# A change to a kernel

A Trainium2 kernel in Tile. Each change is traced through the code before it is run; then its result is given, and at the end why.

## The inputs

From the reference program:

~~~python
kernel_name = 'mk_adj_preln_d4_adj_64_70db6f'
~~~

The reference program's inputs, by name, type and shape:

~~~text
x: float32 [4096, 64]
adj: float32 [4096, 4096]
L0_gnn_intent_embeds: float32 [4096, 32]
L0_gnn_W_sp: float32 [6, 64, 32]
L0_gnn_a_sp: float32 [6, 64]
L0_gnn_W_int: float32 [2, 64, 32]
L0_gnn_a_int: float32 [2, 64]
L0_gnn_W_out: float32 [256, 64]
L0_gnn_a_out: float32 [128]
L1_gnn_r: float32 [1]
L1_gnn_w_att: float32 [128, 1]
L1_gnn_b_att: float32 [1]
L2_gnn_W: float32 [128, 64]
L2_gnn_b: float32 [64]
L3_gnn_weight: float32 [64, 64]
L3_gnn_bias: float32 [64]
~~~

## The kernel

This version passes the check below. Parts that the changes do not touch are left out, as marked.

~~~python
import math
from itertools import zip_longest
from contextlib import ExitStack, contextmanager
import concourse.bass as bass
import concourse.tile as tile
from concourse import bass_isa, mybir
from concourse.masks import make_identity
from concourse._compat import with_exitstack
F32 = mybir.dt.float32
BF16 = mybir.dt.bfloat16
F16 = mybir.dt.float16
F8 = mybir.dt.float8e4
I32 = mybir.dt.int32
# ... lines 14 to 19 left out
PSUM = bass.MemoryType.PSUM
DRAM = bass.MemoryType.DRAM
RMAX = bass_isa.ReduceOp.max
P = 128
N = 4096
NB = N // P
D = 64
G = 512
NG = N // G
GB = G // P
JT = 4
NQ = NB // JT
ALPHA = 0.2
LN_EPS = 1e-5
# ... lines 34 to 41 left out
ONE_EXP = float(1 << 23)
LMAX = 400.0
DIST_S = float(1 << 13)
A_MAX = float(D)
DIST_K = 0.55
DIST_B = 3.0
DIST_MAX = 0.75
F_SQ = -0.03703006834951923
# ... lines 50 to 57 stand in the diff
SHIFT_Z = 40.0
VAL = float(1 << 14)
LO = float(1 << 11)
# ... lines 61 to 64 left out
def general_kernel(
    ctx: ExitStack,
# ... lines 67 to 84 left out
):
    nc = tc.nc
    NH, F, O = W_sp.shape[0] + W_int.shape[0], W_sp.shape[1], W_sp.shape[2]
    HS = W_sp.shape[0]
    HI = W_int.shape[0]
    DI = intentT.shape[0]
# ... lines 91 to 93 left out
    D1 = D + 1
    cpool = ctx.enter_context(tc.tile_pool(name="const", bufs=1))
    npool = ctx.enter_context(tc.tile_pool(name="nodes", bufs=1))
    spool = ctx.enter_context(tc.tile_pool(name="small", bufs=2))
# ... lines 98 to 106 left out
    eps_t = const(LN_EPS, "eps_t")
# ... lines 108 to 125 left out
    def layernorm_relu():
        with tc.tile_pool(name="ln", bufs=1) as wide:
            layernorm_relu_in(wide)
    def layernorm_relu_in(wide):
# ... lines 130 to 135 left out
        var = small("ln_var")
        nc.vector.tensor_reduce(var, sq, AX.X, ALU.add)
        nc.scalar.activation(var, var, AF.Sqrt, bias=eps_t, scale=1.0 / D)
# ... lines 139 to 142 left out
        ps = pool.tile([P, G], F32, name="tr", tag="misc")
# ... lines 144 to 147 left out
        ps = pool.tile([P, G], F32, name="row", tag="misc")
# ... lines 149 to 156 left out
        st = pool.tile([width, G], F32, name="sums", tag="sums", bufs=2)
        nc.scalar.copy(st, acc)
        ps = ps_pool.tile([P, GB, width], F32, name="sumsT", tag="misc")
# ... lines 160 to 212 left out
        nc.scalar.activation(dst, t, AF.Exp, scale=1.0 - ALPHA)
    with ExitStack() as l0:
# ... lines 215 to 235 left out
        with ExitStack() as ha:
            hp = ha.enter_context(tc.tile_pool(name="heads", bufs=1))
            work = ha.enter_context(tc.tile_pool(name="hwork", bufs=2))
            ps_acc = ha.enter_context(tc.tile_pool(name="ps_acc", bufs=6, space=PSUM))
# ... lines 240 to 293 left out
            f2 = hp.tile([P, NB, NH], F32, name="f2")
# ... lines 295 to 319 left out
            for g in range(NG):
# ... lines 321 to 331 left out
                accs = [
# ... lines 333 to 350 left out
                for b in range(GB):
                    pt = ps.tile([P, NH // 2, P], F32, name="pairsT", tag="misc")
# ... lines 353 to 388 left out
        with ExitStack() as oa:
            hp = oa.enter_context(tc.tile_pool(name="outatt", bufs=1))
            work = oa.enter_context(tc.tile_pool(name="owork", bufs=2))
            ps_acc = oa.enter_context(tc.tile_pool(name="ps_oacc", bufs=2, space=PSUM))
# ... lines 393 to 422 left out
    with ExitStack() as l1:
        lp = l1.enter_context(tc.tile_pool(name="l1", bufs=1))
        wide = l1.enter_context(tc.tile_pool(name="l1wide", bufs=2))
        work = l1.enter_context(tc.tile_pool(name="l1work", bufs=3))
        ps_acc = l1.enter_context(tc.tile_pool(name="ps_vacc", bufs=2, space=PSUM))
        ps_dist = l1.enter_context(tc.tile_pool(name="ps_dist", bufs=2, space=PSUM))
        ps = l1.enter_context(tc.tile_pool(name="ps_l1", bufs=2, space=PSUM))
# ... lines 430 to 478 left out
        nc.scalar.activation(la, zn, AF.Ln, bias=one_t, scale=1.0)
# ... lines 480 to 483 left out
        left = dot(h, wab[:, 0:1, :].to_broadcast([P, NB, D]), "left")
# ... lines 485 to 488 left out
        XQ = lp.tile([P, NB, D1], F32, name="XQ")
# ... lines 490 to 494 left out
        for dst, scale, fill in (
            (XA, 1.0, lambda t: (nc.vector.memset(t[:, :, D], 1.0),
                                 nc.vector.tensor_copy(t[:, :, D + 1], a))),
            (LDn, m2c, lambda t: (nc.vector.memset(t[:, :, D], 1.0),
                                  nc.vector.tensor_scalar(t[:, :, D + 1], a, c2, None, ALU.mult))),
            (LDs, -2.0, lambda t: (nc.vector.tensor_copy(t[:, :, D], a),
# ... lines 501 to 513 left out
        VQ = lp.tile([P, NB, D1], F32, name="VQ")
# ... lines 515 to 580 left out
        un = norm_of(dot(u, u, "uu"), "un")
        nc.vector.tensor_scalar(un, un, sqc, None, ALU.mult)
        arg = small("arg")
# ... lines 584 to 611 left out
    with ExitStack() as l2:
        lp = l2.enter_context(tc.tile_pool(name="l2", bufs=1))
        work = l2.enter_context(tc.tile_pool(name="l2work", bufs=2))
        ps_acc = l2.enter_context(tc.tile_pool(name="ps_nacc", bufs=2, space=PSUM))
        ps = l2.enter_context(tc.tile_pool(name="ps_l2", bufs=3, space=PSUM))
# ... lines 617 to 664 left out
    with ExitStack() as l3:
        lp = l3.enter_context(tc.tile_pool(name="l3", bufs=1))
        work = l3.enter_context(tc.tile_pool(name="l3work", bufs=3))
        ps_acc = l3.enter_context(tc.tile_pool(name="ps_sacc", bufs=2, space=PSUM))
        ps = l3.enter_context(tc.tile_pool(name="ps_l3", bufs=2, space=PSUM))
# ... lines 670 to 684 left out
        after = lp.tile([P, P], BF16, name="after")
# ... lines 686 to 702 left out
        for g in range(NG):
            acc = ps_acc.tile([D, G], F32, name="sacc", tag="sacc")
            later = None
            for q in reversed(range(NQ)):
# ... lines 707 to 709 left out
                for t in reversed(range(JT)):
# ... lines 711 to 717 left out
                    if j > 0:
                        now = work.tile([P, G], BF16, name="later", tag="later")
# ... lines 720 to 723 left out
                        later = now
# ... lines 725 to 769 left out
):
    nc = tc.nc
    NH, F, O = W_sp.shape[0] + W_int.shape[0], W_sp.shape[1], W_sp.shape[2]
    HS = W_sp.shape[0]
    HI = W_int.shape[0]
    DI = intentT.shape[0]
# ... lines 776 to 778 left out
    D1 = D + 1
    fpool = top.enter_context(tc.tile_pool(name="flag", bufs=1))
    again = fpool.tile([P, 1], I32, name="again")
    ctx = ExitStack()
    cpool = ctx.enter_context(tc.tile_pool(name="const", bufs=1))
    npool = ctx.enter_context(tc.tile_pool(name="nodes", bufs=1))
    spool = ctx.enter_context(tc.tile_pool(name="small", bufs=2))
# ... lines 786 to 792 left out
    def const(value, name):
        t = consts[:, len(const_names) : len(const_names) + 1]
        const_names.append(name)
        nc.vector.memset(t, value)
        return t
    eps_t = const(LN_EPS, "eps_t")
# ... lines 799 to 804 left out
    x = npool.tile([P, NB, D], F32, name="x")
    halves = [slice(b, b + NB // 2) for b in range(0, NB, NB // 2)]
    def load_x(form="(b p) f -> p b f"):
        for bs in halves:
# ... lines 809 to 815 stand in the diff
            t,
            adjT[q * JT * P : (q + 1) * JT * P, g * G : (g + 1) * G].rearrange(
# ... lines 818 to 822 left out
    def in_order():
# ... lines 824 to 826 left out
        start = next(k for k in reversed(range(len(traced))) if traced[k] is mark) + 1
# ... lines 828 to 840 left out
    def over(col, width):
        return col.unsqueeze(2).to_broadcast([P, col.shape[1], width])
    def load_rows(pool, c):
        raw = pool.tile([P, HW], F32, name="raw", tag="raw", bufs=2)
        nc.sync.dma_start(raw, adjT[c % NB * P : (c % NB + 1) * P, c // NB * HW : (c // NB + 1) * HW])
        return raw
    def check_rows(raw, at):
        nc.vector.scalar_tensor_tensor(
            raw, raw, 0.0, raw, ALU.is_gt, ALU.not_equal, accum_out=bad[:, at : at + 1]
# ... lines 850 to 859 stand in the diff
        nc.vector.tensor_reduce(mean, x[:, bs], AX.X, ALU.add)
        yield False
        nc.vector.tensor_scalar(mean, mean, 1.0 / D, None, ALU.mult)
        nc.vector.tensor_tensor(hb, x[:, bs], over(mean, D), ALU.subtract)
        yield False
        sq = wide.tile([P, nb, D], F32, name="ln_sq", tag=tag)
        if act:
            nc.scalar.activation(sq, hb, AF.Square)
        else:
            nc.vector.tensor_tensor(sq, hb, hb, ALU.mult)
# ... lines 870 to 878 stand in the diff
        with ExitStack() as ln:
            wide = pool or ln.enter_context(tc.tile_pool(name="ln", bufs=2))
            for bs in halves:
                for _ in norm_steps(bs, wide, tag, act=pool is None):
                    pass
    def transpose_to(dst, src, cols, pool, engine_copy):
        ps = pool.tile([P, G], F32, name="tr", tag="misc")
        for b, s in enumerate(src):
            nc.tensor.transpose(ps[:cols, b * P : (b + 1) * P], s, ident)
        engine_copy(dst, ps[:cols, : len(src) * P])
    def row_of(cols, pool):
        ps = pool.tile([P, G], F32, name="row", tag="misc")
# ... lines 891 to 897 left out
    def by_node(acc, width, pool, ps_pool):
        st = pool.tile([width, G], F32, name="sums", tag="sums", bufs=2)
        nc.scalar.copy(st, acc)
        ps = ps_pool.tile([P, GB, width], F32, name="sumsT", tag="misc")
# ... lines 902 to 914 left out
    with ExitStack() as l0:
# ... lines 916 to 1007 left out
        later = [[(mask_d[q][1].bitcast(F8), edges_of(q, 1))] for q in range(NQ)]
# ... lines 1009 to 1029 left out
        def staggered(*streams):
            live, left = [], list(streams)
# ... lines 1032 to 1092 left out
        def value_part(hd, yb, yc, bs, src, s, pz):
            nc.vector.tensor_tensor(pz, src, over(fz[:, s, bs, hd], O), ALU.mult)
            yield 1
            if s == 0 and hd >= HS:
                parts = [yb[:, c, bs] for c in range(3)]
# ... lines 1098 to 1117 left out
        def factor_parts(i, fs):
            nc.vector.tensor_scalar(fs, fz[:, i], VAL, None, ALU.mult)
            yield 1
            parts = [fd[:, :, :, 3 * i + c] for c in range(3)]
# ... lines 1122 to 1126 left out
        with ExitStack() as pa:
            hp = pa.enter_context(tc.tile_pool(name="prep", bufs=1))
# ... lines 1129 to 1165 left out
            rows = spool.tile([P, 1], F32, name="rows")
# ... lines 1167 to 1172 left out
            now = value_tiles()
# ... lines 1174 to 1261 left out
        with ExitStack() as ha:
            hp = ha.enter_context(tc.tile_pool(name="heads", bufs=2))
# ... lines 1264 to 1266 left out
            ps_acc = ha.enter_context(tc.tile_pool(name="ps_acc", bufs=1, space=PSUM))
# ... lines 1268 to 1291 left out
            for hf in range(2):
# ... lines 1293 to 1301 left out
                for hd in range(NH):
# ... lines 1303 to 1321 left out
                    if hf == 0 and hd + 1 < NH:
# ... lines 1323 to 1325 left out
                        now = value_tiles()
                        coming = value_steps(hd + 1, *now, zt, free[2])
                    elif hf == 0 or hd + 1 < NH:
                        now = value_tiles()
# ... lines 1330 to 1340 left out
                    parts = [(accB, yb[:, c]) for c in range(3)]
                    if spatial:
                        parts = [(a, yb[:, c].bitcast(F16)) for c, a in enumerate((accB, accL))]
# ... lines 1344 to 1445 left out
                        pf = ps.tile([P, GB, NS, NH], F32, name="pf", tag="misc")
# ... lines 1447 to 1481 left out
                    def finish_unit(hf=hf, hd=hd, ev=ev, fme=fme):
# ... lines 1483 to 1487 left out
                            pt = ps.tile([P, GB, NS, O], F32, name="pt", tag="misc")
# ... lines 1489 to 1507 left out
                        pt = by_block(2)
# ... lines 1509 to 1555 left out
        lq = ctx.enter_context(tc.tile_pool(name="l1", bufs=1))
# ... lines 1557 to 1583 left out
        a, pc, pm, pinv, pabs, left, nrb = (
            lq.tile([P, NB], F32, name=n) for n in ("a", "pc", "pm", "pinv", "pabs", "left", "nrb")
        )
        XQ = who[:, :, 0:D1]
        XA_all, LD_all = (lq.tile([P, N], F32, name=n) for n in ("XAf", "LDf"))
# ... lines 1589 to 1598 left out
        def layer1_nodes(bs, work, aug):
            n = bs.stop - bs.start
            yield from norm_steps(bs, work, "fat")
            hb = h[:, bs]
            def fat(name):
                return work.tile([P, n, D], F32, name=name, tag="fat")
# ... lines 1605 to 1669 left out
        def layer1_sides(bs, ps, aug):
            for b0 in range(bs.start, bs.stop, OB):
                sides = (XC, C_XL, P), (LC, C_XH, P), (XH, C_XH2, KA), (LH, C_XH3, KA)
                for i, (dst, c, cols) in enumerate(sides):
                    pt = ps.tile([P, OB * P], F16, name="trd", tag="misc")
# ... lines 1675 to 1681 left out
        def layer1_scores(work, ps):
            parts = work.tile([P, 3, NB], F32, name="parts", bufs=1)
# ... lines 1684 to 1692 left out
            pt = ps.tile([3 * NB, P], F32, name="ppt", tag="misc")
            nc.tensor.transpose(pt, parts.rearrange("p c b -> p (c b)"), ident)
            rows = work.tile([3 * NB, P], BF16, name="prows", bufs=1)
# ... lines 1696 to 1700 left out
        NK = HO2 // G
        OB = HO2 // P
        with ExitStack() as ob:
            hp = ob.enter_context(tc.tile_pool(name="outatt", bufs=1))
            work = ob.enter_context(tc.tile_pool(name="owork", bufs=2))
            ps_acc = ob.enter_context(tc.tile_pool(name="ps_oacc", bufs=6, space=PSUM))
# ... lines 1707 to 1745 left out
            with in_order():
# ... lines 1747 to 1768 left out
                def parts(g, i):
# ... lines 1770 to 1827 left out
            def finish_unit(u, evs):
# ... lines 1829 to 1849 left out
                for k in range(NK):
# ... lines 1851 to 1867 left out
                    b0 = u * OB + k * GB
# ... lines 1869 to 1871 left out
            for u in range(4):
                us = slice(u * HO2, (u + 1) * HO2)
                hs = slice((u % 2) * HO2, (u % 2 + 1) * HO2)
# ... lines 1875 to 1879 left out
                for q in range(NQ):
# ... lines 1881 to 1888 left out
                    for t in range(0, JT, 2):
# ... lines 1890 to 1901 left out
                        for acc, Y, E in products:
                            for i in range(2):
                                for k in range(NK):
                                    sums = nc.tensor.matmul(
# ... lines 1906 to 1929 left out
                    if q == 0 and pending:
                        finish_unit(*pending)
                        beside = layer1_nodes(slice((u - 1) * OB, u * OB), work, aug)
# ... lines 1933 to 1946 left out
                for k in range(NK):
# ... lines 1948 to 1956 left out
                    evs.append(ev)
                pending = (u, evs)
            with behind(sums.ins):
                layer1_sides(slice(0, NB - OB), ps, aug)
            finish_unit(*pending)
            for _ in layer1_nodes(slice(NB - OB, NB), work, aug):
                pass
            layer1_sides(slice(NB - OB, NB), ps, aug)
# ... lines 1965 to 1974 left out
    nc.vector.scalar_tensor_tensor(tmp, left, -1.0, left, ALU.mult, ALU.max)
# ... lines 1976 to 1990 left out
    nc.vector.tensor_scalar(w2_, wall[:, 4:5], LMAX, None, ALU.is_gt)
    nc.vector.tensor_tensor(w1, w1, w2_, ALU.add)
# ... lines 1993 to 1999 stand in the diff
        nc.vector.tensor_scalar(rb, nrb, -1.0, None, ALU.mult)
        noid = fp.tile([P, P], BF16, name="noid")
# ... lines 2002 to 2004 left out
            nc.gpsimd.memset(one3[r : r + 3, :], 1.0)
        work = es.enter_context(tc.tile_pool(name="pfwork", bufs=2))
# ... lines 2007 to 2013 stand in the diff
            ps_l = ss.enter_context(tc.tile_pool(name="ps_l", bufs=2, space=PSUM))
            ps_f = ss.enter_context(tc.tile_pool(name="ps_f", bufs=2, space=PSUM))
            ps_a = ss.enter_context(tc.tile_pool(name="ps_a", bufs=1, space=PSUM))
            def ways(gi, gj):
                return [(gj, gi)] if gi == gj else [(gj, gi), (gi, gj)]
            def load_edges(gi, gj):
                for src, tgt in ways(gi, gj):
# ... lines 2021 to 2025 left out
            def score_pair(src, tgt, b0):
                if b0 == 0:
# ... lines 2028 to 2030 left out
                for b in range(b0, b0 + 2):
# ... lines 2032 to 2035 left out
                    pls.append(pl)
                for k, pl in enumerate(pls):
                    rs = slice(k * O, (k + 1) * O)
                    nc.tensor.matmul(
                        pl, lhsT=one3[rs], rhs=MOV[rs, grp(tgt)], start=False, stop=True
                    )
                for k, pl in enumerate(pls):
                    j = src * GB + b0 + k
                    nc.scalar.activation(
                        sg[:, b0 + k, :], pl, AF.Sigmoid, bias=rb[:, j : j + 1], scale=1.0
                    )
            def distance(gi, gj, b):
                if b == 0:
                    far[gi, gj] = work.tile([P, GB, G], F32, name="yt", tag="yt", bufs=3)
                js = slice((gj * GB + b) * P, (gj * GB + b + 1) * P)
# ... lines 2051 to 2053 left out
                nc.scalar.activation(
# ... lines 2055 to 2057 left out
                    bias=nb_t,
# ... lines 2059 to 2078 left out
            def turn(gi, gj, t0):
                F_, v = far[gi, gj], sig[gi, gj]
                for t in range(t0, t0 + 2):
                    pf = ps_f.tile([P, G], F32, name="pf", tag="pf")
# ... lines 2083 to 2086 left out
                    nc.vector.scalar_tensor_tensor(
                        v[:, t, :], pf, F_K3, v[:, t, :], ALU.add, ALU.mult
                    )
            def add_up(acc, low, row, src, w, start, stop):
                cols, r, n = (slice(0, D), low, D) if row is None else (slice(D1 - 32, D1), row, 32)
                nc.tensor.matmul(
                    acc[r : r + n, :], lhsT=XQ[:, src, cols], rhs=w, start=start, stop=stop
                )
            def sums(gi, gj, t0):
                if t0 == 0:
                    if gj == 0:
                        accs[gi] = ps_a.tile([P, G], F32, name="acci", tag="acci")
                    accs["j"] = ps_a.tile([P, G], F32, name="accj", tag="accj")
                acci, accj, w = accs[gi], accs["j"], sig[gj, gi]
                if gi == gj:
                    j = gj * GB + t0
                    last = t0 + 2 == GB
                    add_up(accj, 0, None, j, w[:, t0], t0 == 0, last)
                    add_up(acci, D, None, j + 1, w[:, t0 + 1], gi == 0 and t0 == 0, last)
                    return
                v = sig[gi, gj]
                for c in range(t0, t0 + 2):
                    add_up(accj, 0, None, gi * GB + c, v[:, c], c == 0, c == GB - 1)
                    add_up(acci, D, None, gj * GB + c, w[:, c], gj == 0 and c == 0, False)
            def last_column(gi, gj, t0):
                acci, accj, w = accs[gi], accs["j"], sig[gj, gi]
                if gi == gj:
                    for b in range(GB) if t0 else ():
                        j = gj * GB + b
                        r = b // 2 * 32
                        if b % 2:
                            add_up(acci, 0, r, j, w[:, b], gi == 0, True)
                        else:
                            add_up(accj, 0, D + r, j, w[:, b], True, True)
                    return
                v = sig[gi, gj]
                for k in range(2):
                    c = t0 + k
# ... lines 2125 to 2142 stand in the diff
            with in_order():
                for n in range(-2, len(jobs) + 1):
                    done, now, soon, later = (job(n + k) for k in range(-1, 3))
                    if later and n + 2 > 0:
                        load_edges(*later)
                    for s in range(4):
# ... lines 2149 to 2153 left out
                        if s % 2 == 0 and now and now[0] != now[1]:
                            turn(*now, s)
                        if s % 2 and now:
                            sums(*now, s - 1)
                        if s == 2 and now:
                            last_column(*now, 0)
                        if later:
# ... lines 2161 to 2175 stand in the diff
            return wide.tile([P, n], F32, name=name, tag=name)
# ... lines 2177 to 2183 stand in the diff
                    pt[:, b, :], lhsT=VT[:, c : c + P], rhs=fold_v, start=True, stop=True
                )
            gs = slice(g * GB, (g + 1) * GB)
            nc.vector.tensor_tensor(VQ[:, gs, :], pt, over(pabs[:, gs], D1), ALU.mult)
            yield False
        t = fat("xv")
# ... lines 2190 to 2195 left out
        nc.vector.scalar_tensor_tensor(g, xu, m2c, VQ[:, bs, D], ALU.mult, ALU.add)
        nc.vector.tensor_tensor(g, g, pinv[:, bs], ALU.mult)
        t = fat("xg")
        nc.vector.tensor_tensor(t, hb, over(g, D), ALU.mult)
        yield False
        nc.vector.tensor_tensor(V, V, t, ALU.subtract)
        t = fat("vv")
# ... lines 2203 to 2205 left out
        nc.vector.tensor_tensor(xu, xu, g, ALU.subtract)
        nc.vector.tensor_tensor(xu, xu, f[:, bs], ALU.mult)
        uu, un, arg = scal("uu"), scal("un"), scal("arg")
# ... lines 2209 to 2219 stand in the diff
        nc.vector.tensor_tensor(uu, uu, arg, ALU.mult)
        nc.vector.tensor_tensor(xu, xu, arg, ALU.mult)
        num, den, one2, pp = scal("mnum"), scal("mden"), scal("one2"), scal("pp")
        nc.vector.tensor_scalar(one2, xu, p2c, 1.0, ALU.mult, ALU.add)
        nc.vector.tensor_tensor(den, ac2[:, bs], uu, ALU.mult)
        nc.vector.tensor_tensor(den, den, one2, ALU.add)
        nc.vector.tensor_scalar(den, den, MIN_NORM, None, ALU.max)
        nc.vector.scalar_tensor_tensor(pp, xu, 2.0, ab, ALU.mult, ALU.add)
# ... lines 2228 to 2239 stand in the diff
        nc.vector.tensor_tensor(V, V, over(arg, D), ALU.mult)
        yield False
        t = fat("xn")
        nc.vector.tensor_tensor(t, hb, over(num, D), ALU.mult)
        yield False
        nc.vector.tensor_tensor(V, V, t, ALU.add)
# ... lines 2246 to 2257 stand in the diff
        nc.vector.tensor_reduce(qsel, ids, AX.X, ALU.add)
        bsel = cp.tile([P, NB], F32, name="bsel")
        nc.vector.tensor_reduce(bsel, ids.rearrange("p q c -> p c q"), AX.X, ALU.add)
        fold_h = cp.tile([P, D], F32, name="fold_h")
        nc.vector.scalar_tensor_tensor(
            fold_h, ident[:, D:], 1.0 / LO, ident[:, 0:D], ALU.mult, ALU.add
        )
        cnt16 = cp.tile([P, G], BF16, name="cnt16")
        ps = es.enter_context(tc.tile_pool(name="ps_l23", bufs=2, space=PSUM))
        lp = es.enter_context(tc.tile_pool(name="l2f", bufs=1))
        work = es.enter_context(tc.tile_pool(name="l2fwork", bufs=2))
# ... lines 2269 to 2274 left out
        for i, unit in enumerate((1.0 / VALH, 1.0 / (LO * VALH))):
            half = w2e[i * D : (i + 1) * D, :]
            nc.gpsimd.dma_start(half, W2[D : 2 * D, :])
            nc.gpsimd.tensor_scalar(half, half, unit, None, ALU.mult)
        w3 = lp.tile([D, D], F32, name="w3f")
        nc.gpsimd.dma_start(w3, W3)
        b3t = lp.tile([P, D], F32, name="b3f")
        nc.gpsimd.dma_start(b3t, b3.unsqueeze(0).to_broadcast([P, D]))
# ... lines 2283 to 2292 stand in the diff
            in_=ones,
            pattern=[[-1, P]],
            compare_op=ALU.is_gt,
            fill=0.0,
# ... lines 2297 to 2321 stand in the diff
            return tc.issue_after(ready[-1].ins)
        with not_before_nodes():
            lat = lp.tile([P, P], BF16, name="lat")
            nc.vector.memset(lat, 0.0)
            for q in range(4):
                qs = slice(q * O, (q + 1) * O)
                nc.vector.tensor_copy(lat[qs, qs], aft[qs, qs])
            lat_all = lp.tile([P, O], BF16, name="lat_all")
            for q in range(4):
                qs = slice(q * O, (q + 1) * O)
# ... lines 2332 to 2341 left out
            pm3 = ps.tile([P, D], F32, name="pm3", tag="misc")
# ... lines 2343 to 2345 left out
            nc.scalar.activation(M3, M3, AF.Sqrt, scale=1.03 * D)
            nc.vector.tensor_scalar(M3, M3, 1e-30, None, ALU.max)
            Q3 = lp.tile([P, 1], F32, name="Q3")
            nc.vector.reciprocal(Q3, M3)
            nc.vector.tensor_scalar(w3, w3, Q3[0:D], VAL, ALU.mult, ALU.mult)
            fold_3 = lp.tile([P, D], F32, name="fold_3f")
            nc.vector.tensor_scalar(fold_3, fold_h, M3, 2.0**27 / VAL, ALU.mult, ALU.mult)
# ... lines 2353 to 2359 stand in the diff
                D,
                ps,
                nc.scalar.copy,
            )
        def layer2_group(b0, part, deg):
            bs = slice(b0, b0 + GB)
            pz = ps.tile([P, GB, 2 * D], F32, name="pz", tag="misc")
            for b in range(GB):
                c = (b0 + b) * P
# ... lines 2369 to 2389 left out
            nc.scalar.activation(nrm, nrm, AF.Sqrt)
            yield
            nc.vector.reciprocal(nrm, nrm)
# ... lines 2393 to 2396 left out
            for wait in norm_steps(bs, work, "sq2"):
                if wait:
                    yield
            hT = work.tile([D, G], F32, name="hT3", tag="hT3")
            transpose_to(hT, [h[:, b, :] for b in range(b0, b0 + GB)], D, ps, nc.scalar.copy)
            yield
            pu = ps.tile([P, GB, D], F32, name="psup", tag="misc")
# ... lines 2404 to 2407 left out
            nc.scalar.copy(SS[:, bs, 0, :], pu)
            yield
            lo = work.tile([P, GB, D], F32, name="lo3", tag="lo3")
            nc.vector.tensor_tensor(lo, pu, SS[:, bs, 0, :], ALU.subtract)
            nc.scalar.activation(SS[:, bs, 1, :], lo, AF.Copy, scale=LO)
            nc.gpsimd.tensor_tensor(xg, xg, b3t.unsqueeze(1).to_broadcast([P, GB, D]), ALU.add)
        def rows_of_edges(width):
            m = work.tile([P, JT * HW], U8, name="m2", tag="m2", bufs=3)
            return m.rearrange("p (t i) -> p t i", i=width)
        def in_turn(one, other):
# ... lines 2418 to 2425 stand in the diff
                nc.vector.tensor_scalar(late_x[lo, hf], pl[hi], VBITS, None, ALU.min)
# ... lines 2427 to 2433 stand in the diff
                for t in range(JT):
                    j = q * JT + t
                    for k in range(NS):
                        nc.tensor.matmul(
# ... lines 2438 to 2445 stand in the diff
                    for k in range(NS):
                        nc.tensor.matmul(
# ... lines 2448 to 2455 stand in the diff
            nc.gpsimd.tensor_copy(cnt16, cf)
            ev = [work.tile([P, G], F32, name="ev2", tag="ev2", bufs=NS) for _ in range(NS)]
            for k in range(NS):
                (nc.vector.tensor_copy if k % 2 else nc.scalar.copy)(ev[k], accs[k])
            pl = ps.tile([P, G], F32, name="plate", tag="misc")
            nc.tensor.matmul(pl, lhsT=lat, rhs=cnt16, start=True, stop=True)
            rank_rows(pl, 0)
            pd = ps.tile([P, GB, NS], F32, name="pdeg", tag="misc")
# ... lines 2464 to 2469 left out
            nc.vector.reciprocal(deg, deg)
            in_turn_all(*(layer2_group(g * GB, ev[g], deg[:, g, :]) for g in range(NS)))
            pl = ps_acc.tile([P, G], F32, name="plate1", tag="nacc")
            def segment(k):
                acc, dc = (ps_acc.tile([P, G], F32, name=n, tag="nacc") for n in ("nacc", "dc"))
                m8 = [rows_of_edges(G).bitcast(F8) for _ in range(2)]
                for q in range(NQ):
# ... lines 2477 to 2481 left out
                for j in range(NB):
                    nc.tensor.matmul(
                        acc,
                        lhsT=HH[:, j].rearrange("p s d -> p (s d)"),
# ... lines 2486 to 2507 left out
                pd = ps.tile([P, GB], F32, name="pdeg1", tag="misc")
# ... lines 2509 to 2517 left out
                nc.vector.tensor_scalar(deg, pd, 1.0, 1.0, ALU.add, ALU.max)
                nc.vector.reciprocal(deg, deg)
# ... lines 2520 to 2531 stand in the diff
            pvs = {ik: ps_v.tile([P, G], F32, name="pv", tag="pv") for ik in both[:-1]}
            pool, tag = (ps, "misc") if u else (ps_v, "pv")
# ... lines 2534 to 2552 left out
        def clamp(pvs, most):
            w = work.tile([P, 2, HO2], I16, name="w3b", tag="w3b")
            for i, k in both:
                wk = w[:, i, k * G : (k + 1) * G]
                if k or most and i:
# ... lines 2558 to 2561 left out
        def add_up(u, j0, w):
            if j0 == 0:
                accs[u] = [ps_acc.tile([P, G], F32, name="sacc", tag="sacc") for _ in range(NK)]
            for i, j in enumerate(range(j0, j0 + 2)):
# ... lines 2566 to 2576 left out
            for k, acc in enumerate(accs.pop(u)):
                (nc.vector.tensor_copy if k else nc.scalar.copy)(ev[:, k, :], acc)
            return u, ev
        def bring(u, ev):
            for k in range(NK):
                b0 = (u * NK + k) * GB
                pn = ps.tile([P, GB, D], F32, name="pn3", tag="misc")
# ... lines 2584 to 2592 left out
                nc.vector.tensor_tensor(og, pn, x[:, b0 : b0 + GB, :], ALU.add)
                nc.sync.dma_start(
                    out[b0 * P : (b0 + GB) * P, :].rearrange("(b p) f -> p b f", p=P), og
                )
        with in_order():
            for n in range(4 * PAIRS):
                u, j0 = n // PAIRS, n % PAIRS * 2
                if j0 % (2 * JT) == 0:
                    q, at = j0 // JT, u % 2 * HO2
                    edges = rows_of_edges(HO2)
                    for i in range(2):
                        nc.sync.dma_start(
                            edges[:, i * JT : (i + 1) * JT],
# ... lines 2606 to 2628 stand in the diff
            wide = es.enter_context(tc.tile_pool(name="finwide", bufs=2))
            VT = vp.tile([P, N], F32, name="VT")
            fold_v = vp.tile([P, D1], F32, name="fold_v")
            nc.vector.tensor_copy(fold_v[:, 0:D], ident[:, 0:D])
# ... lines 2633 to 2640 stand in the diff
            )
            nc.vector.tensor_scalar(f, pm, hrow, None, ALU.mult)
            nc.vector.tensor_tensor(f, f, pc, ALU.mult)
            nc.vector.tensor_tensor(f2, f, f, ALU.mult)
            nc.vector.tensor_tensor(pf, f, pc, ALU.mult)
# ... lines 2646 to 2652 stand in the diff
    ctx.close()
    general = nc.values_load(again[0:1, 0:1], min_val=0, max_val=1)
    with tc.If(general == 1):
# ... lines 2656 to 2682 left out
def kernel(**inputs):
# ... lines 2684 to 2686 left out
    from concourse import mybir as _mybir
    from concourse.bass_utils import run_bass_kernel_spmd as _run
    nc = _bacc.Bacc("TRN2", target_bir_lowering=False, num_devices=1)
    arrays, args = {}, []
    for name in _INS:
# ... lines 2692 to 2694 left out
        args.append(nc.dram_tensor(f"in_{name}_dram", a.shape, _mybir.dt.from_np(a.dtype), kind="ExternalInput").ap())
    for i, (shape, dtype) in enumerate(_OUTS):
        dt = _mybir.dt.from_np(_np.dtype(dtype))
        args.append(nc.dram_tensor(f"out_{i}_dram", shape, dt, kind="ExternalOutput").ap())
# ... lines 2699 to 2703 left out
~~~

## The check

Each version is built for the chip and then run in the instruction-level simulator with its race detector on. The run must end, and the outputs must be finite and agree with the reference within bounds. A version can fail by a data race, a semaphore race, a deadlock, NaN or inf, wrong values, a read of memory that it has not written, or a refusal by the build. The simulator fills memory that was never written with NaN and refuses most reads of bytes that still belong to an earlier tile. Tile gives a tile its slot at its first write; tiles of one tag take their slots in the order in which the code first writes them, while other ready work may be reordered; a deadlock over slots is found when the kernel is built. The race detector takes semaphore waits and drains, with what follows from them, as order. Queue order serves between TensorE's matmuls and transposes, except in the row-tile case below; on another engine it does not order a compute instruction's write after an earlier compute instruction's read, whatever the distance. It also counts as data races, when nothing orders them, two engines on one PSUM bank and 32-partition quadrant, reads included; two matmuls from different row tiles of one tiling mode into one bank and quadrant; and two Pool instructions in which different Q7 cores both read or both write the same 16 partitions, the cores being counted from each operand's start partition. A wait on an engine's compute instruction covers its earlier compute instructions. Most reads of SBUF or PSUM bytes last written under another tensor's name are refused, padding included.

## Change 1, to the kernel above

~~~diff
--- before.py
+++ after.py
@@ -50,8 +50,10 @@
 F_K1 = 0.010207503250773534
 F_K3 = 0.00035329103868535786
 F_C = 1186.920286584489
+ROOT_BITS = float(0x5F3759DF)
 HW = N // 2
 NS = HW // G
+QB = NB // 4
 HB = NB // 2
 EDGE = 56.0
 EDGES4 = 0x38383838
@@ -809,7 +811,7 @@
             nc.sync.dma_start(x[:, bs], x_in.rearrange(form, p=P)[:, bs])
     load_x("(p b) f -> p b f")
     h = npool.tile([P, NB, D], F32, name="h")
-    bad = npool.tile([P, 2 * NB + 2 + NB // 2], F32, name="bad")
+    bad = npool.tile([P, 3 * NB + 2], F32, name="bad")
     def load_adj(apool, g, q):
         t = apool.tile([P, JT, G], F32, name="adj", tag="adj")
         nc.sync.dma_start(
@@ -850,10 +852,21 @@
         )
     def count_odd(pool, c):
         check_rows(load_rows(pool, c), c)
-    todo = iter(range(2 * NB))
+    todo = list(range(2 * NB))
     def small(name, width=NB):
         return spool.tile([P, width], F32, name=name, tag=name)
-    def norm_steps(bs, wide, tag, act=True):
+    def inverse_root(name, v, pool):
+        y, t = (pool.tile([P, v.shape[1]], F32, name=n, tag=n) for n in (name, name + "t"))
+        nc.vector.tensor_scalar(
+            y.bitcast(I32), v.bitcast(I32), -0.5, ROOT_BITS, ALU.mult, ALU.add
+        )
+        for _ in range(3):
+            nc.gpsimd.tensor_tensor(t, y, y, ALU.mult)
+            nc.gpsimd.tensor_tensor(t, t, v, ALU.mult)
+            nc.gpsimd.tensor_scalar(t, t, -0.5, 1.5, ALU.mult, ALU.add)
+            nc.gpsimd.tensor_tensor(y, y, t, ALU.mult)
+        return y
+    def norm_steps(bs, wide, tag, act=True, beside=False):
         nb = bs.stop - bs.start
         hb = h[:, bs]
         mean = small("ln_mean", NB // 2)[:, 0:nb]
@@ -870,9 +883,15 @@
         yield act
         var = small("ln_var", NB // 2)[:, 0:nb]
         nc.vector.tensor_reduce(var, sq, AX.X, ALU.add)
-        nc.scalar.activation(var, var, AF.Sqrt, bias=eps_t, scale=1.0 / D)
-        yield True
-        nc.vector.reciprocal(var, var)
+        if beside:
+            nc.gpsimd.tensor_scalar(var, var, 1.0 / D, LN_EPS, ALU.mult, ALU.add)
+            yield True
+            var = inverse_root("ln_root", var, wide)
+            yield True
+        else:
+            nc.scalar.activation(var, var, AF.Sqrt, bias=eps_t, scale=1.0 / D)
+            yield True
+            nc.vector.reciprocal(var, var)
         nc.vector.scalar_tensor_tensor(hb, hb, 0.0, over(var, D), ALU.max, ALU.mult)
         yield False
     def layernorm_relu(pool=None, tag="wide"):
@@ -1993,7 +2012,7 @@
     nc.vector.tensor_scalar(w1, w1, 0.0, None, ALU.is_gt)
     nc.vector.tensor_copy(again, w1)
     general = nc.values_load(again[0:1, 0:1], min_val=0, max_val=1)
-    def pairs_fast(es, VT):
+    def pairs_fast(es, VT, nodes):
         fp = es.enter_context(tc.tile_pool(name="pf", bufs=1))
         one3 = fp.tile([P, P], BF16, name="one3")
         rb = fp.tile([P, NB], F32, name="rb")
@@ -2007,7 +2026,8 @@
         nc.scalar.preload_act_table_set("sigmoid_and_others")
         def grp(g):
             return slice(g * G, (g + 1) * G)
-        jobs = [(gi, gj) for gi in range(NG) for gj in range(gi + 1)]
+        jobs = [(gi, gj) for gi in reversed(range(NG)) for gj in range(gi + 1)]
+        ends = []
         edges, sig, far, accs, squares = {}, {}, {}, {}, {}
         with ExitStack() as ss:
             ps_u = ss.enter_context(tc.tile_pool(name="ps_u", bufs=2, space=PSUM))
@@ -2125,18 +2145,29 @@
                     add_up(accj, 0, D + k * 32, gi * GB + c, v[:, c], t0 == 0, t0 > 0)
                     add_up(acci, 0, k * 32, gj * GB + c, w[:, c], gj == 0 and t0 == 0, False)
             def bring(gi, gj):
+                accj = accs.pop("j")
+                if gi == NG - 1:
+                    nc.vector.tensor_copy(VT[:, grp(gj)], accj)
+                else:
+                    nc.vector.tensor_tensor(VT[:, grp(gj)], VT[:, grp(gj)], accj, ALU.add)
                 if gi == gj:
                     acci = accs.pop(gi)
-                    nc.vector.tensor_copy(VT[0:D, grp(gi)], acci[D : 2 * D])
-                    nc.vector.tensor_copy(VT[D : 2 * D, grp(gi)], acci[0:D])
-                nc.vector.tensor_tensor(VT[:, grp(gj)], VT[:, grp(gj)], accs.pop("j"), ALU.add)
+                    for to, r in ((0, D), (D, 0)):
+                        half = VT[to : to + D, grp(gi)]
+                        nc.vector.tensor_tensor(half, half, acci[r : r + D], ALU.add)
+                    if gi % 2 == 0 and gi:
+                        ends.append(nodes(gi * GB, lambda: ps_f.tile([P, G], F32, name="pf", tag="pf")))
                 del far[gi, gj]
                 for way in ways(gi, gj):
                     del sig[way], edges[way]
             def check_edges():
-                c = next(todo, None)
-                if c is not None:
-                    count_odd(work, c)
+                count_odd(work, todo.pop(0))
+            def end_nodes(most):
+                while ends and most:
+                    wait = next(ends[0], None)
+                    if wait is None:
+                        ends.pop(0)
+                    most = 0 if wait else most - 1
             def job(n):
                 return jobs[n] if 0 <= n < len(jobs) else None
             load_edges(*jobs[0])
@@ -2161,15 +2192,18 @@
                             distance(*later, s)
                             if s % 2:
                                 square(*later, s - 1)
+                        busy = bool(ends)
+                        end_nodes(1 if later else 2)
                         if s == 1 and soon:
                             factor(*soon)
-                        if n >= 0 and (s == 2 or s == 0 and (not now or now[0] == now[1])):
+                        if n >= 0 and not busy and (s == 2 or s == 0 and (not now or now[0] == now[1])):
                             check_edges()
                         if s == 3 and soon:
                             weigh(*soon)
                             for _ in range(2 if n < 0 else 0):
                                 check_edges()
-    def finish_steps(bs, VQ, VT, fold_v, pabs, f, f2, kp, pf, ac2, wide, ps):
+        return ends
+    def finish_steps(bs, VQ, VT, fold_v, pabs, f, f2, kp, pf, ac2, wide, bank, beside):
         n = bs.stop - bs.start
         V, hb, ab = VQ[:, bs, 0:D], h[:, bs], a[:, bs]
         def scal(name):
@@ -2177,7 +2211,7 @@
         def fat(name):
             return wide.tile([P, n, D], F32, name=name, tag="fat")
         for g in range(bs.start // GB, bs.stop // GB):
-            pt = ps.tile([P, GB, D1], F32, name="pvt", tag="misc")
+            pt = bank()[:, 0 : GB * D1].rearrange("p (b d) -> p b d", d=D1)
             for b in range(GB):
                 c = (g * GB + b) * P
                 nc.tensor.matmul(
@@ -2209,11 +2243,19 @@
         nc.vector.tensor_reduce(uu, t, AX.X, ALU.add)
         nc.vector.tensor_tensor(uu, uu, f2[:, bs], ALU.mult)
         nc.vector.tensor_scalar(un, uu, MIN_NORM, None, ALU.max)
-        nc.scalar.activation(un, un, AF.Sqrt)
-        yield True
-        nc.vector.tensor_tensor(arg, un, kp[:, bs], ALU.mult)
-        nc.scalar.activation(arg, arg, AF.Tanh)
-        nc.vector.reciprocal(un, un)
+        if beside:
+            yield False
+            norm, un = un, inverse_root("un_root", un, wide)
+            nc.gpsimd.tensor_tensor(norm, norm, un, ALU.mult)
+            nc.gpsimd.tensor_tensor(arg, norm, kp[:, bs], ALU.mult)
+            yield True
+            nc.scalar.activation(arg, arg, AF.Tanh)
+        else:
+            nc.scalar.activation(un, un, AF.Sqrt)
+            yield True
+            nc.vector.tensor_tensor(arg, un, kp[:, bs], ALU.mult)
+            nc.scalar.activation(arg, arg, AF.Tanh)
+            nc.vector.reciprocal(un, un)
         yield True
         nc.vector.scalar_tensor_tensor(arg, un, rabs, arg, ALU.mult, ALU.mult)
         nc.vector.tensor_tensor(uu, uu, arg, ALU.mult)
@@ -2228,12 +2270,17 @@
         nc.vector.tensor_tensor(pp, pp, uu, ALU.add)
         nc.vector.tensor_tensor(pp, pp, den, ALU.mult)
         nc.vector.tensor_scalar(pp, pp, 1e-36, None, ALU.max)
-        nc.scalar.activation(pp, pp, AF.Sqrt)
+        if beside:
+            yield False
+            pp = inverse_root("pp_root", pp, wide)
+        else:
+            nc.scalar.activation(pp, pp, AF.Sqrt)
         nc.vector.scalar_tensor_tensor(num, uu, cc, one2, ALU.mult, ALU.add)
         nc.vector.reciprocal(den, den)
         nc.vector.tensor_tensor(arg, arg, pf[:, bs], ALU.mult)
         yield True
-        nc.vector.reciprocal(pp, pp)
+        if not beside:
+            nc.vector.reciprocal(pp, pp)
         nc.vector.scalar_tensor_tensor(den, pp, maxn, den, ALU.mult, ALU.min)
         nc.vector.tensor_tensor(arg, arg, den, ALU.mult)
         nc.vector.tensor_tensor(num, num, den, ALU.mult)
@@ -2246,12 +2293,14 @@
         yield False
         nc.vector.tensor_tensor(x[:, bs], x[:, bs], V, ALU.add)
         yield False
-        yield from norm_steps(bs, wide, "fat")
+        yield from norm_steps(bs, wide, "fat", beside=beside)
     VALH = float(1 << 12)
     VBITS = 128.0
-    def layers_fast(es, wide, *sums):
+    CHECKS_3 = 29
+    def layers_fast(es, wide, nodes, ends, parts, ready):
         HO2 = N // 4
         NK = HO2 // G
+        HH, SS = parts
         cp = es.enter_context(tc.tile_pool(name="lconst", bufs=1))
         ids = ident.rearrange("p (q c) -> p q c", q=4)
         qsel = cp.tile([P, 4], F32, name="qsel")
@@ -2283,10 +2332,6 @@
         sel = lp.tile([P, NB * O], BF16, name="sel")
         nc.gpsimd.memset(sel, 0.0)
         nc.gpsimd.memset(sel[:, :: O + 1], 1.0)
-        HH, SS = (
-            t.rearrange("p (b s d) -> p b s d", s=2, d=D)
-            for t in (XA_all.bitcast(F16)[:, 0:N], XA_all.bitcast(F16)[:, N:])
-        )
         aft = lp.tile([P, P], F32, name="aftf")
         nc.gpsimd.affine_select(
             out=aft,
@@ -2297,25 +2342,12 @@
             base=0,
             channel_multiplier=1,
         )
-        ready = []
-        QB = NB // 4
-        def nodes(bs):
-            yield from finish_steps(bs, *sums, wide, ps)
-            hs = wide.tile([P, QB, D], F32, name="hs", tag="fat")
-            nc.scalar.activation(HH[:, bs, 0, :], h[:, bs], AF.Copy, scale=VALH)
-            yield True
-            ready.append(
-                nc.vector.scalar_tensor_tensor(
-                    hs, h[:, bs], VALH, HH[:, bs, 0, :], ALU.mult, ALU.subtract
-                )
-            )
-            nc.scalar.activation(HH[:, bs, 1, :], hs, AF.Copy, scale=LO)
-        quarters = [nodes(slice(b, b + QB)) for b in range(0, NB, QB)]
+        ends.append(nodes(0, lambda: ps.tile([P, G], F32, name="pvt", tag="misc"), False))
         with in_order():
-            for quarter, after in zip(quarters, quarters[1:] + [iter(())]):
-                most = 7
+            for quarter, after in zip(ends, ends[1:] + [iter(())]):
+                most = 12
                 for wait in quarter:
-                    for _ in range(min(2, most) if wait else 0):
+                    for _ in range(min(3, most) if wait else 0):
                         next(after, None)
                         most -= 1
         def not_before_nodes():
@@ -2353,7 +2385,7 @@
         late, late_x = (lp.tile([P, 2, G], BF16, name=n) for n in ("late", "late_x"))
         hT2 = lp.tile([D + 1, N], F32, name="hT2")
         nc.gpsimd.memset(hT2[D : D + 1, :], 1.0)
-        for b0 in range(0, NB, GB):
+        for b0 in reversed(range(0, NB, GB)):
             transpose_to(
                 hT2[0:D, b0 * P : (b0 + GB) * P],
                 [h[:, b, :] for b in range(b0, b0 + GB)],
@@ -2418,8 +2450,13 @@
             for _ in zip_longest(one, other):
                 pass
         def in_turn_all(*groups):
-            for pair in zip(groups[::2], groups[1::2]):
+            for n, pair in enumerate(zip(groups[::2], groups[1::2])):
                 in_turn(*pair)
+                some_checks(3 - n)
+        def some_checks(left):
+            n = len(todo) - CHECKS_3
+            for _ in range(-(-n // left)):
+                count_odd(work, todo.pop(0))
         def rank_rows(pl, hf):
             nc.vector.tensor_scalar(late[:, hf], pl, VBITS, None, ALU.min)
             for lo, hi in ((slice(0, D), slice(D, P)), (slice(D, P), slice(0, D))):
@@ -2427,7 +2464,7 @@
         with tc.tile_pool(name="ps_nacc", bufs=6, space=PSUM) as ps_acc:
             accs = [ps_acc.tile([P, G], F32, name="nacc", tag="nacc") for _ in range(NS)]
             dc = ps_acc.tile([P, G], F32, name="dc", tag="nacc")
-            for q in range(NQ):
+            for n, q in enumerate(reversed(range(NQ))):
                 m = rows_of_edges(HW)
                 nc.sync.dma_start(m, mask_d[q][0])
                 m8 = m.bitcast(F8)
@@ -2438,8 +2475,8 @@
                             accs[k],
                             lhsT=HH[:, j].rearrange("p s d -> p (s d)"),
                             rhs=m8[:, t, k * G : (k + 1) * G],
-                            start=(j == 0),
-                            stop=(j == NB - 1),
+                            start=(n == 0 and t == 0),
+                            stop=(n == NQ - 1 and t == JT - 1),
                         )
                 for t in range(JT):
                     j = q * JT + t
@@ -2448,8 +2485,8 @@
                             dc[k * O : (k + 1) * O, :],
                             lhsT=sel[:, j * O : (j + 1) * O],
                             rhs=m8[:, t, k * G : (k + 1) * G],
-                            start=(j == 0),
-                            stop=(j == NB - 1),
+                            start=(n == 0 and t == 0),
+                            stop=(n == NQ - 1 and t == JT - 1),
                         )
             cf = work.tile([P, G], F32, name="cf", tag="cf")
             nc.vector.tensor_copy(cf, dc)
@@ -2520,12 +2557,15 @@
                 return layer2_group(HB + k * GB, ev, deg)
             for k in range(0, NS, 2):
                 in_turn(segment(k), segment(k + 1))
+                some_checks(1)
+            assert len(todo) == CHECKS_3
             rank_rows(pl, 1)
         ps_acc = es.enter_context(tc.tile_pool(name="ps_sacc", bufs=2, space=PSUM))
         ps_v = es.enter_context(tc.tile_pool(name="ps_v", bufs=4, space=PSUM))
         PAIRS = NB // 2
-        c = next(todo)
+        c = todo.pop(0)
         rows = load_rows(work, c)
+        halves_done = 0
         edges, accs, last, ready = None, {}, None, None
         both = [(i, k) for i in range(2) for k in range(NK)]
         def ranks(u, j0):
@@ -2606,23 +2646,25 @@
                             mask_d[q + i][u // 2][:, :, at : at + HO2],
                         )
                 pvs = ranks(u, j0)
-                checks = u and (n - PAIRS) % 3
+                checks = n >= 4 * PAIRS - 2 * CHECKS_3
                 w = clamp(pvs, checks)
                 if checks:
-                    if checks == 1:
-                        check_rows(rows[:, 0 : HW // 2], c)
-                    else:
-                        check_rows(rows[:, HW // 2 :], 2 * NB + 2 + (n - PAIRS) // 3)
-                        c = next(todo, None)
-                        if c is not None:
-                            rows = load_rows(work, c)
+                    i, odd = divmod(halves_done, 2)
+                    check_rows(
+                        rows[:, odd * (HW // 2) : (odd + 1) * (HW // 2)],
+                        2 * NB + 2 + i if odd else c,
+                    )
+                    halves_done += 1
+                    if odd and todo:
+                        c = todo.pop(0)
+                        rows = load_rows(work, c)
                 done = add_up(*last) if last else None
                 if ready:
                     bring(*ready)
                 ready, last = done, (u, j0, w)
             nc.vector.tensor_reduce(bad[:, 0:1], bad, AX.X, ALU.add)
             bring(*add_up(*last))
-        assert next(todo, None) is None
+        assert not todo
     with tc.If(general == 0):
         with ExitStack() as es:
             vp = es.enter_context(tc.tile_pool(name="vq", bufs=1))
@@ -2633,8 +2675,6 @@
             nc.vector.tensor_tensor(
                 fold_v[:, D:], ident[:, D + 31 : D + 32], ident[:, P - 1 :], ALU.add
             )
-            with ExitStack() as pe:
-                pairs_fast(pe, VT)
             nc.vector.tensor_scalar(pabs, pabs, sqc, 2.0 * F_C, ALU.mult, ALU.mult)
             f, f2, kp, pf, ac2 = (
                 vp.tile([P, NB], F32, name=n) for n in ("finf", "finf2", "kp", "finpf", "ac2")
@@ -2646,7 +2686,28 @@
             nc.vector.reciprocal(kp, pm)
             nc.vector.tensor_scalar(kp, kp, sqc, None, ALU.mult)
             nc.vector.tensor_scalar(ac2, a, c2, None, ALU.mult)
-            layers_fast(es, wide, XQ, VT, fold_v, pabs, f, f2, kp, pf, ac2)
+            HH, SS = (
+                t.rearrange("p (b s d) -> p b s d", s=2, d=D)
+                for t in (XA_all.bitcast(F16)[:, 0:N], XA_all.bitcast(F16)[:, N:])
+            )
+            ready = []
+            def nodes(b0, bank, beside=True):
+                bs = slice(b0, b0 + QB)
+                yield from finish_steps(
+                    bs, XQ, VT, fold_v, pabs, f, f2, kp, pf, ac2, wide, bank, beside
+                )
+                hs = wide.tile([P, QB, D], F32, name="hs", tag="fat")
+                nc.scalar.activation(HH[:, bs, 0, :], h[:, bs], AF.Copy, scale=VALH)
+                yield True
+                ready.append(
+                    nc.vector.scalar_tensor_tensor(
+                        hs, h[:, bs], VALH, HH[:, bs, 0, :], ALU.mult, ALU.subtract
+                    )
+                )
+                nc.scalar.activation(HH[:, bs, 1, :], hs, AF.Copy, scale=LO)
+            with ExitStack() as pe:
+                ends = pairs_fast(pe, VT, nodes)
+            layers_fast(es, wide, nodes, ends, (HH, SS), ready)
         odd = spool.tile([P, 1], F32, name="odd")
         nc.gpsimd.partition_all_reduce(odd, bad[:, 0:1], P, RMAX)
         nc.vector.tensor_scalar(again, odd, 0.0, None, ALU.is_gt)
~~~

### Trace

1. The diff, hunk by hunk.
- New constants `ROOT_BITS` and `QB` (8).
- `bad` grows from 82 to 98 columns.
- `todo` becomes a list. `inverse_root` is new (VectorE, then Pool), and `norm_steps` gains `beside`.
- `pairs_fast` takes `nodes`, reverses `gi` and adds `ends`.
- `bring` copies for gi = 7 and otherwise adds; the two `acci` halves are added; `nodes` generators start for gi = 6, 4, 2 with bank tag "pf".
- `check_edges` is skipped while `ends` is busy.
- `finish_steps` takes `bank` and `beside`.
- `layers_fast` receives HH and SS, and appends `nodes(0, …, False)`.
- The layer 2 loops run over reversed q, with new start/stop flags.
- `some_checks` is new; layer 3 half-checks run for n ≥ 6.
- The f, f2, kp, pf, ac2 and `pabs` work moves ahead of `pairs_fast`.

2. VT: is every column written before an add? The first row is gi = 7 with gj = 0..7, and `tensor_copy(VT[:, grp(gj)], accj)` writes all eight groups. At (7,7) the copy comes first, then `tensor_tensor(half, half, acci[r : r + D])`. Each half has one SBUF and one PSUM input. By the Trainium skill, VectorE may take at most one tensor input from PSUM, so this fits; the two-SBUF-quadrant rule is not touched.

3. Are the sums complete when `nodes(24)` starts? The (6,6) job is n = 14. `bring` for it runs in trip 15, after all rows 7 and 6. Groups 6 and 7 receive only from gi ≥ their own number and from their own `acci`. The same holds for 4 (n = 25) and 2 (n = 32).

4. Does `nodes` overwrite operands that pairs still need? It writes XQ, h, x and HH for blocks 24..31. XQ is read as `XQ[:, src, cols]`, with src in gi or gj; after row 6 every group is at most 5. HH is the first half of `XA_all` in F16, columns 3072..4095 for these blocks. The `distance` operands are left out, but a node-major layout in the same columns would likewise be finished with. Tile orders accesses to the same tensor. SS is first written in layer 2.

5. `inverse_root`: bits times -0.5 plus 0x5F3759DF goes through fp32 into int32. Rounding of about 64 to 128 units is a small seed error, and three Newton trips remove it. For `pp`, floored at 1e-36, y is near 1e18 and y*y near 1e36, which is finite. Pool touches only SBUF tiles, and all operands start at partition 0, so each core keeps its own partitions. Values passing between engines get Tile's waits. Six new tags of 32 bytes with two buffers are under 1 KiB even with padding room.

6. Bank use: `bank()[:, 0 : GB * D1]` is 260 of 512 columns, within one bank. "pf" has two slots, shared with `turn` in code order. The last generator (gi = 2) starts at n = 33 and allocates its two banks in its first steps, long before `ps_f` closes after n = 36.

7. Check counts. Trip n = -1 gives 2. Trips 0..36 give 37 at s = 2, plus 8 diagonal and one trailing at s = 0, so 48 before busy trips are removed. Roughly 25 yields per generator make busy about six trips after n = 15, six after 26, and 33..36, so about 28 checks remain. That leaves about 36 in `todo`, above 29. `some_checks(3)`, `(2)`, `(1)` then consume all the excess; the second `(1)` has nothing left. The exact yield count includes omitted lines, but the margin is several checks. `assert len(todo) == CHECKS_3` is met.

8. Layer 3: `checks = n >= 4 * PAIRS - 2 * CHECKS_3`, that is n ≥ 64 - 58 = 6. There are 58 halves, i = 0..28. First trip: n = 6, i = 0, even, column c. n = 7: column 66, next row block loaded. Middle trip: n = 35 is half 29, i = 14, odd, column 80. Last trip: n = 63 is half 57, i = 28, column 94; `todo` is empty, so `assert not todo` holds.

9. Are all columns of `bad` written before `nc.vector.tensor_reduce(bad[:, 0:1], bad, AX.X, ALU.add)`? The reduce spans columns 0..97. Columns 0..63 come from full or first-half checks, 66..94 from second halves. Columns 64 and 65 belong to lines left out, since the passing version also needed them. Columns 95, 96 and 97 have no printed writer.

Previously the second halves filled 66..81, i = 0..15, which is exactly all 82 columns. That version therefore needed no initial fill, and its passing shows none. A memset of `bad` among omitted lines would close this; none is printed, and the line after the tile is `def load_adj`.

10. Layer 2 flags: `start=(n == 0 and t == 0)` falls on q = 7, t = 0, once per accumulator and per row slice of `dc`; stop falls on q = 0, t = 3. `hT2` is written in full in reverse. That is sound.

11. Interleaving: by the end of n = 36 the gi = 2 generator has had about 28 steps, so little or nothing remains to run beside `nodes(0)`. No slot cycle on "fat" appears.

12. Weighing: the pipeline of nodes beside pairs holds by reversed order. An access with no visible writer is the final reduce over columns 95..97 of `bad`. It is met on every schedule if no earlier line fills the tile. The forecast is a read of unwritten SBUF in that reduce, with real doubt because an omitted memset would make this version pass.

Verdict before the run: it reads memory that it has not written, or goes out of bounds (chance of passing: 47 in 100).

### Result

The version read memory that it had not written, or went out of bounds.

~~~text
RuntimeError: Attempt to read data for sbuf tensor bad_89 (id: 12) accessed memory that's partially uninitialized
~~~

## Trying a fix

Step 9 of the trace found it. `bad_89` is the tile `bad`, 3 * 32 + 2 = 98 columns. The 29 second halves fill 66..94, so the final `tensor_reduce` reads 95..97 unwritten. The width must be 2 * NB + 2 + CHECKS_3 = 95.

~~~diff
--- before.py
+++ after.py
@@ -55,4 +55,5 @@
 NS = HW // G
 QB = NB // 4
+CHECKS_3 = 29
 HB = NB // 2
 EDGE = 56.0
@@ -812,5 +813,5 @@
     load_x("(p b) f -> p b f")
     h = npool.tile([P, NB, D], F32, name="h")
-    bad = npool.tile([P, 3 * NB + 2], F32, name="bad")
+    bad = npool.tile([P, 2 * NB + 2 + CHECKS_3], F32, name="bad")
     def load_adj(apool, g, q):
         t = apool.tile([P, JT, G], F32, name="adj", tag="adj")
@@ -2297,5 +2298,4 @@
     VALH = float(1 << 12)
     VBITS = 128.0
-    CHECKS_3 = 29
     def layers_fast(es, wide, nodes, ends, parts, ready):
         HO2 = N // 4
~~~

With 95 columns the whole-tile reduce ends at column 94, the last one a second half writes; 0..63 come from the other checks and 64 and 65 likely from left-out lines, as before. The tile shrinks, so no space is added, and the check order stays. The remaining risk is a fault that the stopped run hid, such as a race or a wrong value from `inverse_root` or the reordered pairs. That risk is modest. Chance of passing: 88 in 100.

The patched version passed the check.

The run bears out the width and the count: 95 columns are all written before the reduce, and no hidden fault appeared in the simulator (the patched version was not run on a chip). The patch cures the fault and gives up nothing. "The width must be" 95 is too strong: ending the reduce's input at column 94 would do as well. The pass also shows that lines left out write columns 64 and 65, since the reduce reads them and no printed line writes them.

## Why change 1 failed

The rule, from the check's description, is that memory must be written before it is read, and a reduction over the whole tile reads every column allocated. Before the change the width `2 * NB + 2 + NB // 2` followed the number of second halves, 16, so columns 66 to 81 ended exactly with the tile.

On a chip (not run) the sum would take in leftover SBUF bytes, and the code feeds it through `partition_all_reduce` into `again`. Positive leftovers could start the general path needlessly, and negative ones could hide a real odd count.

The trace in hindsight. Step 9 decided it and holds, and so does its supporting argument that the earlier 82 columns were filled exactly. Its doubt about an omitted fill is settled by the message.

Step 1 is loose in "The layer 2 loops run over reversed q": of the two loops over `q` in layer 2 only the first is reversed, and the one in `segment` still reads `for q in range(NQ)`.

Step 11 is loose in "has had about 28 steps": 28 (4 + 8 + 8 + 8) is only a ceiling, because `most = 0 if wait else most - 1` ends a visit at each waiting yield. Its "little or nothing remains" is neither shown nor refuted, since some of the generator's lines are left out.

Step 7's 48 is right; its 28 and 36 are estimates resting on left-out lines. The build got past `assert len(todo) == CHECKS_3`, which settles the count that layer 3 starts from. Step 4's remark on `distance` operands rests on left-out lines, though the patched version passed with that code as it was.

To carry over. When a change alters how many results are written into a shared tally tile, count the columns written against the width allocated, because a reduction over the whole tile reads every column.
